# A change to a kernel

A Trainium2 kernel in raw Bass. Each change is traced through the code before it is run; then its result is given, and at the end why.

## The inputs

From the reference program:

~~~python
kernel_name = 'mk_xattn_seq_d2_seqx_r8_557a71'
~~~

The reference program's inputs, by name, type and shape:

~~~text
x: float32 [2, 512, 160]
ctx_2048: float32 [2, 154, 256]
fside_S_0: float32 [512]
L0_xattn_W_q: float32 [160, 160]
L0_xattn_W_k: float32 [256, 160]
L0_xattn_W_v: float32 [256, 160]
L0_xattn_W_k_ip: float32 [256, 160]
L0_xattn_W_v_ip: float32 [256, 160]
L0_xattn_W_out: float32 [160, 160]
L0_xattn_b_out: float32 [160]
L1_xattn_a1_wq: float32 [160, 1280]
L1_xattn_a1_wk: float32 [160, 1280]
L1_xattn_a1_wv: float32 [160, 1280]
L1_xattn_a1_wo: float32 [1280, 160]
L1_xattn_a1_bo: float32 [160]
L1_xattn_a2_wq: float32 [160, 1280]
L1_xattn_a2_wk: float32 [256, 1280]
L1_xattn_a2_wv: float32 [256, 1280]
L1_xattn_a2_wo: float32 [1280, 160]
L1_xattn_a2_bo: float32 [160]
L1_xattn_ff_w1: float32 [160, 1280]
L1_xattn_ff_b1: float32 [1280]
L1_xattn_ff_w2: float32 [640, 160]
L1_xattn_ff_b2: float32 [160]
L1_xattn_ln1_g: float32 [160]
L1_xattn_ln1_b: float32 [160]
L1_xattn_ln2_g: float32 [160]
L1_xattn_ln2_b: float32 [160]
L1_xattn_ln3_g: float32 [160]
L1_xattn_ln3_b: float32 [160]
~~~

## The kernel

This version passes the check below. Parts that the changes do not touch are left out, as marked.

~~~python
import concourse.bass as bass
from concourse import mybir
from contextlib import ExitStack
B, S, C = 2, 512, 160
T, E = 154, 256
NIP = 4
TT = T - NIP
HEADS = 20
P = 128
QT = S // P
NT = B * QT
N = B * S
CT = C - P
# ... lines 14 to 17 left out
PAIRS = HEADS // 2
G4 = HEADS // 4
FF = 4 * C
FCH = FF // P
# ... lines 22 to 29 left out
EPS_LN = 1e-5
TINY = 1e-30
SEM_SCALE = 0.5
def cross_attention_block_kernel(nc, A, out):
# ... lines 34 to 38 left out
    with ExitStack() as stack:
# ... lines 40 to 48 left out
        ident = sb("ident", [P, P])
        X = sb("X", [P, NT, C])
        nTm, nTt = sb("nTm", [P, N]), sb("nTt", [3 * CT, N])
        var, root = sb("var", [P, NT]), sb("root", [P, NT])
        bn6, mv, rstd = sb("bn6", [P, NT, 6]), sb("mv", [P, NT, 2]), sb("rstd", [P, NT])
        gcol = sb("gcol", [P, 12])
        scrap = sb("scrap", [P, 1])
# ... lines 56 to 104 left out
        XN = sb("XN", [P, NT, C + 2 * CT])
        nTh, nTl, nT3 = sb("nTh", [P, N], F32R), sb("nTl", [P, N], F32R), sb("nT3", [3 * CT, N], F32R)
# ... lines 107 to 143 left out
        by_act, by_dve = sem("by_act"), sem("by_dve")
        hi_ready = sem("hi_ready")
        dve_step = sem("dve_step")
# ... lines 147 to 149 left out
        square_ready, root_ready = sem("square_ready"), sem("root_ready")
# ... lines 151 to 167 left out
        def make(pe, name):
            k = index[name]
            if 8 <= k < index["n1_m0"]:
                taken(pe, USES[k - 8][0])
            return bank_of(name)
        def taken(eng, name):
            eng.wait_ge(by_act if USES[index[name]][1] == "act" else by_dve, count[name])
        def made(eng, name):
            eng.wait_ge(ps_ready, index[name] + 1)
            return bank_of(name)
# ... lines 178 to 182 left out
        xn_ready, xn3_ready, bias_added = sem("xn_ready"), sem("xn3_ready"), sem("bias_added")
        nh_ready, nl_ready = sem("nh_ready"), sem("nl_ready")
        names = ("raw", "rawo", "w", "wv", "wo", "s", "m", "p", "pt", "t", "ph", "pd", "pv", "rden", "rsp", "o",
                 "kh", "kc", "qh", "vh", "misc6", "misc7", "taken6", "taken7")
        at = [{n: sem(f"{n}_{kind}") for n in names} for kind in ("self", "cross")]
# ... lines 188 to 223 left out
        def finish(a, kind, ins):
            ins.then_inc(at[a][f"misc{ {n: bk for n, _, bk in MISC[a]}[kind] }"], 1)
# ... lines 226 to 229 left out
        def take(a, kind, ins):
            ins.then_inc(at[a][f"taken{ {n: bk for n, _, bk in MISC[a]}[kind] }"], 1)
        def gone(eng, a, i, v, kind):
            bk, n = shared(a, i, v, kind)
            reach(eng, at[a][f"taken{bk}"], n)
# ... lines 235 to 237 left out
        def _(sp):
# ... lines 239 to 249 left out
            for k in range(3):
                for j, v in enumerate(("g", "b")):
                    col = A[f"L1_xattn_ln{k + 1}_{v}"].rearrange("(c a) -> c a", a=1)
                    sp.dma_start(gcol[:, 4 * k + j:4 * k + j + 1], col[0:P, :]).then_inc(loaded_small, 16)
# ... lines 254 to 285 left out
            sp.wait_ge(xn_ready, 2 * B)
            ff1 = A["L1_xattn_ff_w1"]
            sp.dma_start(f1raw[:, :], ff1[0:P, :]).then_inc(ff_raw, 16)
            for k in range(3):
                sp.dma_start(f1rawt[k * CT:(k + 1) * CT, :], ff1[P:C, :]).then_inc(ff_raw, 16)
# ... lines 291 to 293 left out
            rows = out.rearrange("b (t p) c -> p (b t) c", p=P)
            for k, t in enumerate(range(0, NT, 3)):
                n = min(3, NT - t)
                sp.wait_ge(x_final, k + 1)
                sp.dma_start(rows[:, t:t + n, :], X[:, t:t + n, :]).then_inc(stored, 16)
            sp.wait_ge(stored, 16 * 3)
        @block.gpsimd
        def _(pool):
            steps = 0
# ... lines 303 to 307 left out
            def link(ins):
                nonlocal steps
                steps += 1
                ins.then_inc(pool_step, 1)
                pool.wait_ge(pool_step, steps)
# ... lines 313 to 321 left out
            pool.wait_ge(pool_step, steps)
# ... lines 323 to 328 left out
            for c in range(EC):
                pool.tensor_copy(ipR[:, c, :, :, :], cT[:, c, :, TT:T].rearrange("p b (h n) -> p b h n", h=1)
                                 .broadcast_to([P, B, HEADS, NIP])).then_inc(ip_ready, 1)
            for c in range(EC):
                for b in range(B):
                    pool.tensor_copy(cT4[:, c, b, :, 0:TTAIL],
                                     cT[:, c, b, P:T].rearrange("p (j n) -> p j n", j=1)
                                     .broadcast_to([P, 4, TTAIL])).then_inc(ip_ready, 1)
            def split_weights(names, q, before):
                for n in names:
                    pool.tensor_copy(wh[n][:, :], raw[n][:, :]).then_inc(q["w"], 1)
                    pool.tensor_copy(w3[n][:, :], rawt[n][0:3 * CT, :]).then_inc(q["w"], 1)
# ... lines 341 to 359 left out
            def queries0(i, n):
                if inside(i, 0, 1, QT):
# ... lines 362 to 366 left out
                    pool.tensor_copy(qs0[:, b, g, :], QT0[:, g, bass.ds(i * P + b * S, P)]).then_inc(q0_ready, 1)
# ... lines 368 to 396 left out
            pool.tensor_tensor(X[:, :, :], X[:, :, :], brow[:, 0:1, :].broadcast_to([P, NT, C]), ALU.add)\
                .then_inc(bias_added, 1)
# ... lines 399 to 403 left out
            def after_norm(k):
                pool.wait_ge(xn_ready, B * (k + 1))
                pool.tensor_tensor(X[:, :, :], X[:, :, :], brow[:, k + 1:k + 2, :].broadcast_to([P, NT, C]),
                                   ALU.add).then_inc(bias_added, 1)
            def spread(a, i, b):
# ... lines 409 to 415 left out
                pool.tensor_copy(rsp[:, :, :, :], rden[:, b, :, :].rearrange("p t (h o) -> p t h o", o=1)
                                 .broadcast_to([P, QT, 2, D1])).then_inc(q["rsp"], 1)
# ... lines 418 to 434 left out
            def value_weights2(i):
                if inside(i, 0, 1, PAIRS):
# ... lines 437 to 440 left out
                    for c, src in enumerate((raw, rawt)):
# ... lines 442 to 447 left out
            def ff_weights(i, n):
                if not isinstance(i, int) or i < PAIRS - 1:
# ... lines 450 to 455 left out
                elif n == 2:
                    pool.wait_ge(ff_w, 2)
                    low = slice(0, CT)
                    pool.tensor_tensor(f13[low, :], f1rawt[low, :], f13[low, :].bitcast(F32), ALU.subtract)\
                        .then_inc(ff_w, 1)
                else:
                    pool.tensor_tensor(f1l[:, :], f1raw[:, :], f1h[:, :].bitcast(F32), ALU.subtract)\
# ... lines 463 to 473 left out
                ff_weights(i, 3)
                tails2(i, 4)
                tails2(i, 5)
            bk, n = shared(0, PAIRS - 1, 0, "v")
# ... lines 478 to 486 stand in the diff
        def _(act):
            def copy(out_, in_, **kw):
                return act.activation(out_, in_, ACT.Copy, **kw)
            act.wait_ge(square_ready, 1)
            act.activation(ips[:, 3:4], ips[:, 1:2], ACT.Sqrt).then_inc(root_ready, 1)
            for c in range(EC):
                copy(cT[:, c, :, :], made(act, f"cT{c}")[:, 0:B * T].rearrange("p (b t) -> p b t", b=B))\
# ... lines 494 to 496 left out
            for h in range(B):
                copy(nTm[:, h * S:(h + 1) * S], made(act, f"x_m{h}")).then_inc(by_act, 1)
            for dst, src in [(wke[:, k, c, :, 0:24], wkv0[:, k, c, :]) for k in range(2) for c in range(EC)] + [
                    (wqe[:, :, 0:24], wq0[:, :]), (wqet[:, :, 0:24], wq0t[:, :])]:
                rows = src.shape[0]
                copy(dst.rearrange("p h (r d) -> p h r d", r=3),
                     src.rearrange("p (h r d) -> p h r d", r=1, d=D0)
                     .broadcast_to([rows, HEADS, 3, D0])).then_inc(spread_ready, 1)
            for b in range(B):
                ps = made(act, f"GV_{b}")
                copy(GV[:, b, :, 0:P], ps[:, 0:P].rearrange("p (h t) -> p h t", h=1).broadcast_to([P, HEADS, P]))
                copy(GV[:, b, :, P:TT], ps[:, P:TT].rearrange("p (h t) -> p h t", h=1)
                     .broadcast_to([P, HEADS, TXTAIL]), scale=2.0)
                copy(GV[:, b, :, TT:TT + D0], ps[:, TT:TT + C].rearrange("p (h d) -> p h d", d=D0))
                copy(GV[:, b, :, TT + D0:RHS], ps[:, TT + C:TT + C + NIP].rearrange("p (h n) -> p h n", h=1)
                     .broadcast_to([P, HEADS, NIP])).then_inc(by_act, 1)
            halves = [u[0] for u in USES if u[0][:3] in ("K0_", "Q0_")]
            for n, name in enumerate(halves):
                if n == G4:
                    for b in range(B):
                        ps = made(act, f"VT_{b}")
                        copy(VT0[:, b, :], ps[:, 0:4 * HEADS])
                        copy(VT0t[:, b, :], ps[0:CT, 4 * HEADS:8 * HEADS]).then_inc(by_act, 1)
                    for b in range(B):
                        copy(VW0[:, b, :], made(act, f"VW_{b}")[0:4 * HEADS, 0:C]).then_inc(by_act, 1)
                if n >= 2:
                    taken(act, halves[n - 2])
                cols = B * T if name[0] == "K" else 512
                copy(hi0[:, n % 2, 0:cols], made(act, name)[:, 0:cols],
                     scale=1.0 if name[0] == "K" else D0 ** -0.5).then_inc(hi_ready, 1)
            def exps0(i, k):
# ... lines 528 to 534 left out
                for j in range(4):
                    ins = act.activation(P0[:, k % 5, j, 0:TT],
                                         (bank01, bank23)[k % 2][:, j // 2, j % 2 * T:j % 2 * T + TT],
                                         ACT.Exp, bias=nmax0[:, k % 5, j:j + 1],
                                         accum_out=den0[:, v % B, 4 * g + j:4 * g + j + 1])
                ins.then_inc(p0_ready, 1)
            def evac0(i, k):
# ... lines 542 to 545 left out
                copy(PT0[:, k % 2, :, :], bank45[:, 0, :].rearrange("p (j s) -> p j s", j=4))
                copy(PT0t[:, k % 2, :], bank45[:, 1, 0:P]).then_inc(pt0_ready, 1)
# ... lines 548 to 555 left out
            act.wait_ge(square_ready, 2)
            act.activation(h1[:, :, :], h3[:, :, :], ACT.Sqrt).then_inc(root_ready, 1)
            for b in range(B):
                cols, t = slice(b * S, (b + 1) * S), slice(b * QT, (b + 1) * QT)
                copy(nTm[:, cols], made(act, f"TX_m{b}")).then_inc(by_act, 1)
                copy(nTt[0:CT, cols], made(act, f"TX_t{b}")[0:CT, :]).then_inc(by_act, 1)
                act.wait_ge(f_ready, b + 1)
# ... lines 563 to 586 stand in the diff
                if not isinstance(i, int) or i > 0:
                    arrived(act, a, i, v, "outb")
                copy(wo[:, :], raw["o"][:, :]).then_inc(q["wo"], 1)
            def spread_sums(a, i, v):
                unit = i * B + v + (0 if a == 1 else -1)
# ... lines 592 to 598 stand in the diff
                if not inside(i, v + ahead, B, UNITS):
                    return
                b = (v + ahead) % B
                ps = arrived(act, 0, i, v, kind)
                if kind == "k":
                    copy(kS[0:64, b, 0, :], ps[0:64, :])
                    copy(kS[64:P, b, 1, :], ps[64:P, :]).then_inc(q["kh"], 1)
                elif kind == "q":
                    copy(qS[0:64, b, 0, :], ps[0:64, :], scale=D1 ** -0.5)
                    copy(qS[64:P, b, 1, :], ps[64:P, :], scale=D1 ** -0.5).then_inc(q["qh"], 1)
                else:
# ... lines 610 to 612 left out
                    copy(vH[:, b, 0, :, 0:64], ps[:, :, 0:64])
                    copy(vH[:, b, 1, :, 64:P], ps[:, :, 64:P]).then_inc(q["vh"], 1)
            def copy_keys(i, v, h):
# ... lines 616 to 619 left out
                own, other = (slice(0, 64), slice(64, P)) if h == 0 else (slice(64, P), slice(0, 64))
                copy(kS[other, b, h, :], kS[own, b, h, :]).then_inc(q["kc"], 1)
            def exp1(i, k):
# ... lines 623 to 629 left out
                act.activation(pr[:, k // 4 % 2, k % 4, :], bank[k % 2], ACT.Exp,
                               bias=nmax[:, k // 4 % 2, k % 4:k % 4 + 1],
                               accum_out=den[:, k // 8 % B, k % 4, k // 4 % 2:k // 4 % 2 + 1]).then_inc(q["p"], 1)
            def high_p(i, k):
                reach(act, q["t"], i * 16 + k + 1)
                reach(act, q["pv"], i * 16 + k - 3)
                copy(pH[:, k % 4, :], bank[2 + k % 2]).then_inc(q["ph"], 1)
            def self_attention(i):
                for k in range(16):
# ... lines 639 to 641 left out
                        high1(i, v, STEPS1[step])
                    if step < 2:
                        copy_keys(i, v, step)
                    if step == 2 and v == 1:
                        out_weights(0, i, 0)
# ... lines 647 to 652 stand in the diff
            copy_keys(0, -1, 1)
            exp1(0, 0)
            exp1(0, 1)
            high1(0, -1, "v")
            for k in range(2, 5):
# ... lines 658 to 665 stand in the diff
                    return
                half = k % 2
                reach(act, r["t"], i * 4 + k - 1)
                if half == 0:
                    reach(act, r["rden"], i * B + k // 2 - 1)
                for j in range(2):
                    reach(act, r["m"], i * 8 + 2 * k + j + 1)
                    for h in range(2):
                        ins = act.activation(P2[:, k % 2, 2 * j + h, 0:T], bank[j][:, h * T:(h + 1) * T],
                                             ACT.Exp, bias=nmax2[:, k % 2, 2 * j + h:2 * j + h + 1],
                                             accum_out=den[:, k // 2 % B, 2 * half + j, h:h + 1])
                    ins.then_inc(r["p"], 1)
            def high2(i, v, kind):
# ... lines 679 to 682 left out
                if kind == "k":
                    copy(k2H[0:64, b, 0, :], ps[0:64, 0:T])
                    copy(k2H[64:P, b, 1, :], ps[64:P, 0:T]).then_inc(r["kh"], 1)
                else:
                    copy(q2H[:, b, :], ps, scale=D1 ** -0.5).then_inc(r["qh"], 1)
# ... lines 688 to 693 stand in the diff
                        if k == 1:
                            out_weights(1, i, 0)
# ... lines 696 to 707 stand in the diff
                    reach(act, ff_hid, (c - 2) * B + h + 1)
                    act.activation(gel[:, c % 2, h * S:(h + 1) * S], bank[2 + h], ACT.Gelu,
                                   bias=b1col[:, FCH + c:FCH + c + 1]).then_inc(ff_gel, 1)
        @block.vector
        def _(dve):
            steps = 0
            def link(ins):
                nonlocal steps
                steps += 1
                ins.then_inc(dve_step, 1)
                dve.wait_ge(dve_step, steps)
            link(dve.memset(KB0[:, 0:3, :, :, :].bitcast(F32), 0.0))
            dve.wait_ge(loaded_ctx, 96)
            link(dve.tensor_tensor_reduce(out=ipj[:, :], in0=ipn[:, :], in1=ipn[:, :], scale=1.0, scalar=0.0,
                                          op0=ALU.mult, op1=ALU.add, accum_out=ips[:, 0:1]))
            dve.tensor_scalar(ips[:, 1:2], ips[:, 0:1], TINY, None, ALU.max).then_inc(square_ready, 1)
            dve.wait_ge(root_ready, 1)
            link(dve.tensor_scalar(ips[:, 1:2], ips[:, 3:4], EPS_NORM, None, ALU.max))
            link(dve.reciprocal(ips[:, 2:3], ips[:, 1:2]))
            dve.tensor_scalar(ipj[:, :], ipn[:, :], ips[:, 2:3], None, ALU.mult).then_inc(s_ipn, 1)
            dve.wait_ge(masks_ready, 1)
            heads = ident[:, :].rearrange("p (j r) -> p j r", j=4)
            link(dve.tensor_reduce(low_q[:, :], heads[:, :, 16:24], AX.XY, ALU.add))
            link(dve.tensor_reduce(low_k[:, :], heads[:, :, 8:16], AX.XY, ALU.add))
            dve.tensor_scalar(lows_q[:, :], low_q[:, :], D0 ** -0.5, None, ALU.mult).then_inc(dve_step, 1)
            steps += 1
            link(dve.tensor_scalar(sign_q[:, :], low_q[:, :], -2.0, 1.0, ALU.mult, ALU.add))
            link(dve.tensor_scalar(sign_k[:, :], low_k[:, :], -2.0, 1.0, ALU.mult, ALU.add))
            for h in range(B):
                dve.tensor_copy(nTt[0:CT, h * S:(h + 1) * S], made(dve, f"x_t{h}")[0:CT, :]).then_inc(by_dve, 1)
            dve.tensor_copy(ipT[:, :, :], made(dve, "ipT")[:, 0:EC * B * NIP].rearrange("p (c n) -> p c n", c=EC))\
                .then_inc(by_dve, 1)
            dve.wait_ge(masks_ready, 4)
            for b in range(B):
                ps = made(dve, f"GVt_{b}")
# ... lines 743 to 751 left out
                ins.then_inc(by_dve, 1)
            for b in range(B):
                dve.tensor_tensor(VB0[:, b, :], made(dve, f"VB_{b}")[0:4 * HEADS, 0:C], bmask[:, :], ALU.mult)\
                    .then_inc(by_dve, 1)
            dve.wait_ge(masks_ready, 6)
            for n, (name, _) in enumerate([u for u in USES if u[0][:3] in ("K0_", "Q0_")]):
# ... lines 758 to 760 left out
                if name[0] == "K":
# ... lines 762 to 769 left out
                    ins.then_inc(by_dve, 1)
                else:
# ... lines 772 to 774 left out
                    dve.scalar_tensor_tensor(out=QT0[:, g, h * S:(h + 1) * S], in0=ps, scalar=lows_q[:, 0:1],
                                             in1=tm0[:, n % 2, :], op0=ALU.mult, op1=ALU.add).then_inc(by_dve, 1)
# ... lines 777 to 788 left out
            def norms0(i, k):
                b, g = k // G4, k % G4
                for j in range(4):
# ... lines 792 to 794 left out
                    dve.tensor_tensor_reduce(out=P0[:, k % 5, j, 0:TT], in0=u[:, 0:TT], in1=P0[:, k % 5, j, 0:TT],
                                             scale=1.0, scalar=0.0, op0=ALU.mult, op1=ALU.add,
# ... lines 797 to 813 left out
            dve.tensor_scalar(h3[:, :, :], sq, TINY, None, ALU.max).then_inc(square_ready, 1)
            link(dve.reciprocal(h2[:, :, :], sums))
            batches = [slice(b * QT, (b + 1) * QT) for b in range(B)]
            def wide(t, k, n):
                return t[:, k, :].rearrange("p t (h o) -> p t h o", o=1).broadcast_to([P, QT, HEADS, n])
            for k in batches:
                dve.tensor_tensor(TX[:, k, :, :], text[:, k], wide(h2, k, D0), ALU.mult).then_inc(tx_ready, 1)
            dve.wait_ge(root_ready, 2)
            dve.wait_ge(tx_ready, B)
            link(dve.scalar_tensor_tensor(out=h2[:, :, :], in0=sums, scalar=EPS_NORM, in1=h1[:, :, :],
                                          op0=ALU.mult, op1=ALU.max))
            link(dve.reciprocal(h1[:, :, :], h2[:, :, :]))
            for k in batches:
                link(dve.tensor_tensor(f1[:, k, :, :], dots[:, k], wide(h1, k, NIP), ALU.mult))
                link(dve.scalar_tensor_tensor(out=f2[:, k, :, :], in0=f1[:, k, :, :], scalar=SEM_SCALE,
                                              in1=simg[:, k], op0=ALU.mult, op1=ALU.add))
                link(dve.tensor_reduce(h2[:, k, :], f2[:, k, :, :], AX.X, ALU.max))
                dve.tensor_tensor(f1[:, k, :, :], f2[:, k, :, :], wide(h2, k, NIP), ALU.subtract).then_inc(f_ready, 1)
            dve.wait_ge(loaded_small, 16 * SMALL)
            for b, k in enumerate(batches):
                dve.wait_ge(fe_ready, b + 1)
                link(dve.tensor_reduce(h1[:, k, :], f2[:, k, :, :], AX.X, ALU.add))
                link(dve.reciprocal(h2[:, k, :], h1[:, k, :]))
                link(dve.tensor_tensor(h3[:, k, :], h2[:, k, :], smask[:, :].rearrange("p (t o) -> p t o", o=1)
                                       .broadcast_to([P, QT, HEADS]), ALU.mult))
                dve.tensor_tensor(f1[:, k, :, :], f2[:, k, :, :], wide(h3, k, NIP), ALU.mult).then_inc(fn_ready, 1)
            dve.wait_ge(bias_added, 1)
            for k in range(4):
                dve.tensor_tensor(X[:, 2 * k:2 * k + 2, :], X[:, 2 * k:2 * k + 2, :],
# ... lines 843 to 880 stand in the diff
                    return
                t = (v - 1) % B * QT + 2 * half
                take(a, kind, dve.tensor_tensor(X[:, t:t + 2, :], X[:, t:t + 2, :],
                                                arrived(dve, a, i, v, kind)[:, 0:2 * C]
                                                .rearrange("p (t c) -> p t c", t=2), ALU.add))
            def inverse_sums(a, i, v):
                q = at[a]
                per = 16 if a == 0 else 8
# ... lines 889 to 895 stand in the diff
                ahead = 2 if kind == "k" else 1
                if not inside(i, v + ahead, B, UNITS):
                    return
                b = (v + ahead) % B
                ps = arrived(dve, 0, i, v, kind)
                reach(dve, q[kind + "h"], i * B + v + ahead + 1)
                if kind == "k":
                    dve.wait_ge(zeroed, 1)
                    dve.tensor_tensor(kL[0:64, b, 0, :], ps[0:64, :], kS[0:64, b, 0, :].bitcast(F32), ALU.subtract)
                    ins = dve.tensor_tensor(kL[64:P, b, 1, :], ps[64:P, :], kS[64:P, b, 1, :].bitcast(F32),
                                            ALU.subtract)
                elif kind == "q":
                    dve.scalar_tensor_tensor(out=qS[64:P, b, 0, :], in0=ps[0:64, :], scalar=D1 ** -0.5,
                                             in1=qS[0:64, b, 0, :].bitcast(F32), op0=ALU.mult, op1=ALU.subtract)
                    ins = dve.scalar_tensor_tensor(out=qS[0:64, b, 1, :], in0=ps[64:P, :], scalar=D1 ** -0.5,
                                                   in1=qS[64:P, b, 1, :].bitcast(F32), op0=ALU.mult,
                                                   op1=ALU.subtract)
                else:
                    ps = ps.rearrange("p (k d) -> p k d", k=KC)
                    for h in range(2):
                        c = slice(64 * h, 64 * h + 64)
                        ins = dve.tensor_tensor(vL[:, b, h, :, c], ps[:, :, c], vH[:, b, h, :, c].bitcast(F32),
                                                ALU.subtract)
# ... lines 919 to 925 left out
            def low_p(i, k):
                reach(dve, q["ph"], i * 16 + k + 1)
                dve.tensor_tensor(pL[:, k % 4, :], bank[2 + k % 2], pH[:, k % 4, :].bitcast(F32), ALU.subtract)\
                    .then_inc(q["pd"], 1)
            def scale_out1(i, v):
                if not inside(i, v - 1, B, UNITS):
                    return
                gone(dve, 0, i, v, "sums")
                reach(dve, q["pv"], i * 16 + 8 * v)
                b = (v - 1) % B
                dve.tensor_tensor(oT[:, b, :], bank[4 + b], rbs[:, :], ALU.mult).then_inc(q["o"], 1)
            def self_attention(i):
                for k in range(16):
# ... lines 939 to 941 left out
                    if step in STEPS1:
                        low1(i, v, STEPS1[step])
                    if step == 4:
                        scale_out1(i, v)
# ... lines 946 to 951 stand in the diff
            max1(0, 1)
            low1(0, -1, "v")
            for k in range(2, 5):
# ... lines 955 to 966 stand in the diff
                    return
                for j in range(2):
                    reach(dve, r["s"], i * 8 + 2 * k + j + 1)
                    dve.tensor_reduce(nmax2[:, k % 2, 2 * j:2 * j + 2],
# ... lines 971 to 979 left out
            def values2(i, v):
# ... lines 981 to 987 left out
                for j in range(2):
                    for h in range(2):
                        rows = slice(64 * j + 32 * h, 64 * j + 32 * h + 32)
                        ins = dve.tensor_copy(vZ2t[rows, b, j, 64 * h:64 * h + 64],
                                              ps[rows, P + 64 * h:P + 64 * h + 64])
                take(1, "v", ins)
            def low2(i, v, kind):
# ... lines 995 to 999 left out
                if kind == "k":
                    dve.tensor_tensor(k2L[0:64, b, 0, :], ps[0:64, 0:T], k2H[0:64, b, 0, :].bitcast(F32),
                                      ALU.subtract)
                    ins = dve.tensor_tensor(k2L[64:P, b, 1, :], ps[64:P, 0:T], k2H[64:P, b, 1, :].bitcast(F32),
                                            ALU.subtract)
                else:
                    ins = dve.scalar_tensor_tensor(out=q2L[:, b, :], in0=ps, scalar=D1 ** -0.5,
                                                   in1=q2H[:, b, :].bitcast(F32), op0=ALU.mult, op1=ALU.subtract)
                take(1, kind, ins)
            def scale_out2(i, v):
                gone(dve, 1, i, v, "sums")
                reach(dve, r["pv"], i * 4 + 2 * v + 2)
                dve.tensor_tensor(oT[:, v, :], bank[5], rbs[:, :], ALU.mult).then_inc(r["o"], 1)
            def cross_attention(i):
                for k in range(4):
                    v = k // 2
                    max2(i, k + 2)
                    evac2(i, k + 1)
                    if k % 2 == 0:
                        values2(i, v)
# ... lines 1020 to 1031 stand in the diff
            low2(0, -1, "q")
# ... lines 1033 to 1043 stand in the diff
                    reach(dve, ff_a, c * B + h + 1)
                    reach(dve, ff_gel, c * B + h + 1)
                    reach(dve, ff_out, (c - 2) * B + h + 1)
                    cols = slice(h * S, (h + 1) * S)
                    dve.scalar_tensor_tensor(out=hid[:, c % 2, cols], in0=bank[h], scalar=b1col[:, c:c + 1],
                                             in1=gel[:, c % 2, cols], op0=ALU.add, op1=ALU.mult).then_inc(ff_hid, 1)
            for k, t in enumerate(range(0, NT, 3)):
                n = min(3, NT - t)
                reach(dve, ff_out, (FCH - 1) * B + (t + n - 1) // QT + 1)
                dve.tensor_tensor(X[:, t:t + n, :], X[:, t:t + n, :],
                                  bank[4 + k][:, 0:n * C].rearrange("p (t c) -> p t c", t=n), ALU.add)\
                    .then_inc(x_final, 1)
        @block.tensor
        def _(pe):
            def done(ins):
                ins.then_inc(ps_ready, 1)
            pe.wait_ge(masks_ready, 1)
            pe.wait_ge(loaded_ctx, 96)
            for c in range(EC):
                ps = make(pe, f"cT{c}")
                for b in range(B):
                    pe.transpose(ps[:, b * T:b * T + P], cm[:, b, c * P:(c + 1) * P], ident[:, :])
                    ins = pe.transpose(ps[:, b * T + P:(b + 1) * T], ct[:, b, c * P:(c + 1) * P],
                                       ident[0:TTAIL, 0:TTAIL])
                done(ins)
            def turn(src, kind):
                for part, cols in (("m", slice(0, P)), ("t", slice(P, C))):
                    for h in range(B):
                        ps = make(pe, f"{kind}_{part}{h}")
                        for t in range(QT):
                            ins = pe.transpose(ps[0:cols.stop - cols.start, t * P:(t + 1) * P],
                                               src[:, h * QT + t, cols], ident[:, :])
                        done(ins)
# ... lines 1077 to 1125 left out
            for b in range(B):
                cols = slice(b * S, (b + 1) * S)
# ... lines 1128 to 1144 left out
            def turn0(i, k):
# ... lines 1146 to 1152 left out
                pe.transpose(bank45[:, 1, 0:P], P0t[:, k % 2, :, :], ident[:, :]).then_inc(t0_ready, 1)
# ... lines 1154 to 1175 left out
            for b in range(B):
                pe.wait_ge(tx_ready, b + 1)
                for part, lo, hi in (("m", 0, P), ("t", P, C)):
                    ps = make(pe, f"TX_{part}{b}")
                    for t in range(QT):
                        tx = TX[:, b * QT + t, :, :].rearrange("p h d -> p (h d)")
                        ins = pe.transpose(ps[0:hi - lo, t * P:(t + 1) * P], tx[:, lo:hi], ident[:, :])
                    done(ins)
            outs = []
            for k in range(4):
                ps = make(pe, f"out_{k}")
                outs.append(ps)
                taken(pe, f"TX_t{k // 2}")
                for j in range(2):
                    t, o = slice((2 * k + j) * P, (2 * k + j + 1) * P), ps[:, j * C:(j + 1) * C]
                    pe.matmul(o, nTm[:, t], wo0[:, :], start=(j == 0), stop=False, skip_group_check=True)
                    pe.matmul(o, nTt[0:CT, t], wo0t[:, :], start=False, stop=False, skip_group_check=True)
            for b in range(B):
                pe.wait_ge(fn_ready, b + 1)
                ps = make(pe, f"F_{b}")
                for t in range(QT):
                    ins = pe.transpose(ps[0:4 * HEADS, t * P:(t + 1) * P],
                                       f1[:, b * QT + t, :, :].rearrange("p h n -> p (h n)"), ident[:, :])
                done(ins)
            for k in range(4):
                taken(pe, f"F_{k // 2}")
                for j in range(2):
                    t = slice((2 * k + j) * P, (2 * k + j + 1) * P)
# ... lines 1204 to 1219 stand in the diff
            def by_weights(ps, high, low, third, cols):
                pe.matmul(ps, high, nTh[:, cols], start=True, stop=False)
                pe.matmul(ps, low, nTh[:, cols], start=False, stop=False)
                pe.matmul(ps, high, nTl[:, cols], start=False, stop=False)
                return pe.matmul(ps, third, nT3[:, cols], start=False, stop=True)
            def spread_sums(a, i, v):
                ps = use(pe, a, i, v, "sums")
                reach(pe, at[a]["rsp"], i * B + v + (0 if a == 0 else 1))
                for t in range(QT):
                    ins = pe.transpose(ps[:, t * P:(t + 1) * P], rsp[:, t, :, :], ident[:, :])
                finish(a, "sums", ins)
            def project(a, i, v, half):
                if not inside(i, v - 1, B, UNITS):
                    return
                kind, b = ("outa", "outb")[half], (v - 1) % B
                ps = use(pe, a, i, v, kind)
                reach(pe, at[a]["o"], i * B + v)
                if v == 1:
                    reach(pe, at[a]["wo"], i + 1)
                for j in range(2):
                    t = 2 * half + j
# ... lines 1241 to 1247 stand in the diff
                if not inside(i, v + ahead, B, UNITS):
                    return
                b = (v + ahead) % B
                if kind == "k" and b == 0:
                    reach(pe, q["w"], (i + (v + 2) // 2) * 12 + 12)
                ps = use(pe, 0, i, v, kind)
                if kind != "v":
                    ins = by_weights(ps, wh[kind][:, :], wl[kind][:, :], w3[kind][:, :], slice(b * S, (b + 1) * S))
                else:
                    for k in range(KC):
                        o, cols = ps[:, k * P:(k + 1) * P], slice(b * S + k * P, b * S + (k + 1) * P)
                        pe.matmul(o, nTh[:, cols], wh["v"][:, :], start=(k == 0), stop=False, skip_group_check=True)
                        pe.matmul(o, nTh[:, cols], wl["v"][:, :], start=False, stop=False, skip_group_check=True)
                        pe.matmul(o, nTl[:, cols], wh["v"][:, :], start=False, stop=False, skip_group_check=True)
                        ins = pe.matmul(o, nT3[:, cols], w3["v"][:, :], start=False, stop=True,
                                        skip_group_check=True)
                finish(0, kind, ins)
            def scores1(i, k):
# ... lines 1266 to 1268 left out
                if k % 8 == 0:
                    v = k // 8
                    gone(pe, 0, i, v - 2, "k")
                    gone(pe, 0, i, v - 1, "q")
# ... lines 1273 to 1278 left out
            def turn1(i, k):
# ... lines 1280 to 1282 left out
                for t in range(QT):
                    ins = pe.transpose(bank[2 + k % 2][:, t * P:(t + 1) * P],
                                       pr[:, k // 4 % 2, t, k % 4 * P:(k % 4 + 1) * P], ident[:, :])
                ins.then_inc(q["t"], 1)
            def mix1(i, k):
# ... lines 1288 to 1290 left out
                if k % 8 == 0:
                    reach(pe, q["o"], i * B + k // 8 - 1)
                    gone(pe, 0, i, k // 8 - 1, "v")
# ... lines 1294 to 1313 left out
            turned(1, 1)
            scores1(0, 0)
            scores1(0, 1)
            inputs1(0, -1, "v")
            for k in range(2, 5):
                scores1(0, k)
# ... lines 1320 to 1330 stand in the diff
                    return
                b = v % B
                if kind == "k" and b == 0:
                    reach(pe, r["w"], (i + (v + 2) // 2) * 6 + 6)
# ... lines 1335 to 1338 left out
                else:
                    ins = by_weights(ps, wh["q"][:, :], wl["q"][:, :], w3["q"][:, :], slice(b * S, (b + 1) * S))
# ... lines 1341 to 1354 left out
            def scores2(i, k):
# ... lines 1356 to 1358 left out
                if half == 0:
                    gone(pe, 1, i, k // 2 - 2, "k")
                    gone(pe, 1, i, k // 2 - 2, "q")
                for j in range(2):
                    reach(pe, r["p"], i * 8 + 2 * k + j - 1)
                    o, t = bank[j][:, 0:2 * T], 2 * half + j
                    cols = slice(t * P, (t + 1) * P)
                    pe.matmul(o, q2H[:, b, cols], k2H[:, b, :, :], start=True, stop=False)
                    pe.matmul(o, q2H[:, b, cols], k2L[:, b, :, :], start=False, stop=False)
                    pe.matmul(o, q2L[:, b, cols], k2H[:, b, :, :], start=False, stop=True).then_inc(r["s"], 1)
# ... lines 1369 to 1378 left out
            def turn_tails2(i, k):
# ... lines 1380 to 1383 left out
                pe.transpose(bank[4][:, 0:P], P2t[:, k % 2, :, :], ident[:, :]).then_inc(r["t"], 1)
            def mix2(i, k):
                b, half = k // 2, k % 2
                if half == 0:
                    reach(pe, r["o"], i * B + b)
                    gone(pe, 1, i, b - 1, "v")
# ... lines 1390 to 1398 left out
            def cross_attention(i):
                for k in range(4):
# ... lines 1401 to 1409 left out
                    else:
                        keys_queries2(i, v, "k")
                        turn_tails2(i, k + 1)
                        keys_queries2(i, v, "q")
                        mix2(i, k)
# ... lines 1415 to 1420 stand in the diff
            keys_queries2(0, -1, "k")
            keys_queries2(0, -1, "q")
            scores2(0, 1)
# ... lines 1424 to 1432 stand in the diff
                for h in range(B):
                    reach(pe, free, (c - 1) * B + h + 1)
                    w_ = slice(s * FF + c * P, s * FF + (c + 1) * P)
                    by_weights(bank[2 * s + h], f1h[:, w_], f1l[:, w_], f13[:, w_], slice(h * S, (h + 1) * S))\
                        .then_inc(made_sem, 1)
            def ff_back(c):
                for t in range(NT):
# ... lines 1440 to 1454 left out
def kernel(**inputs):
# ... lines 1456 to 1465 left out
    result = nc.dram_tensor("result", (B, S, C), _mybir.dt.float32, kind="ExternalOutput").ap()
# ... lines 1467 to 1469 left out
~~~

## The check

Each version is built for the chip and then run in the instruction-level simulator with its race detector on. The run must end, and the outputs must be finite and agree with the reference within bounds. A version can fail by a data race, a semaphore race, a deadlock, NaN or inf, wrong values, a read of memory that it has not written, or a refusal by the build. The simulator fills memory that was never written with NaN and refuses most reads of bytes that still belong to an earlier tile. The race detector takes semaphore waits and drains, with what follows from them, as order. Queue order serves between TensorE's matmuls and transposes, except in the row-tile case below; on another engine it does not order a compute instruction's write after an earlier compute instruction's read, whatever the distance. It also counts as data races, when nothing orders them, two engines on one PSUM bank and 32-partition quadrant, reads included; two matmuls from different row tiles of one tiling mode into one bank and quadrant; and two Pool instructions in which different Q7 cores both read or both write the same 16 partitions, the cores being counted from each operand's start partition. A wait on an engine's compute instruction covers its earlier compute instructions. Most reads of SBUF or PSUM bytes last written under another tensor's name are refused, padding included.

## Change 1, to the kernel above

~~~diff
--- before.py
+++ after.py
@@ -478,9 +478,9 @@
             hold(q[f"misc{bk}"], n)
             weights2(0)
             value_weights2(0)
-            after_norm(1)
             tails2(0, 0)
             tails2(0, 1)
+            after_norm(1)
             sweep(pool, PAIRS, cross_attention)
             after_norm(2)
         @block.scalar
@@ -563,24 +563,24 @@
                 act.activation(f2[:, t, :, :], f1[:, t, :, :], ACT.Exp).then_inc(fe_ready, 1)
             for b in range(B):
                 copy(FT[:, b * S:(b + 1) * S], made(act, f"F_{b}")[0:4 * HEADS, :]).then_inc(by_act, 1)
-            def norm_out(n):
-                act.wait_ge(square_ready, n + 2)
-                act.activation(root[:, :], var[:, :], ACT.Sqrt).then_inc(root_ready, 1)
-                act.activation(scrap[:, :], ident[:, 0:1], ACT.Exp if n < 3 else ACT.Gelu)
-                for b in range(B):
-                    act.wait_ge(xn_ready, B * (n - 1) + b + 1)
-                    t = slice(b * QT, (b + 1) * QT)
-                    copy(XN[:, t, C:C + 2 * CT].rearrange("p t (r c) -> p t r c", r=2),
-                         XN[:, t, P:C].rearrange("p t (r c) -> p t r c", r=1).broadcast_to([P, QT, 2, CT]))\
-                        .then_inc(xn3_ready, 1)
+            def norm_root(n, b):
+                act.wait_ge(square_ready, 2 + B * (n - 1) + b + 1)
+                k = slice(b * QT, (b + 1) * QT)
+                act.activation(root[:, k], var[:, k], ACT.Sqrt).then_inc(root_ready, 1)
+                if b == B - 1:
+                    act.activation(scrap[:, :], ident[:, 0:1], ACT.Exp if n < 3 else ACT.Gelu)
+            def norm_high(n, b):
+                act.wait_ge(xn_ready, B * (n - 1) + b + 1)
+                t, cols = slice(b * QT, (b + 1) * QT), slice(b * S, (b + 1) * S)
+                copy(XN[:, t, C:C + 2 * CT].rearrange("p t (r c) -> p t r c", r=2),
+                     XN[:, t, P:C].rearrange("p t (r c) -> p t r c", r=1).broadcast_to([P, QT, 2, CT]))\
+                    .then_inc(xn3_ready, 1)
                 if n == 1:
                     act.wait_ge(loaded_small, 16 * SMALL)
-                for b in range(B):
-                    cols = slice(b * S, (b + 1) * S)
-                    for part, high, rows, c in (("m", nTh, P, 4 * n - 4), ("t", nT3, 3 * CT, 4 * n - 2)):
-                        act.activation(high[0:rows, cols], made(act, f"n{n}_{part}{b}")[0:rows, :], ACT.Identity,
-                                       scale=gcol[0:rows, c:c + 1], bias=gcol[0:rows, c + 1:c + 2])\
-                            .then_inc(nh_ready, 1)
+                for part, high, rows, c in (("m", nTh, P, 4 * n - 4), ("t", nT3, 3 * CT, 4 * n - 2)):
+                    act.activation(high[0:rows, cols], made(act, f"n{n}_{part}{b}")[0:rows, :], ACT.Identity,
+                                   scale=gcol[0:rows, c:c + 1], bias=gcol[0:rows, c + 1:c + 2])\
+                        .then_inc(nh_ready, 1)
             def out_weights(a, i, v):
                 q = at[a]
                 reach(act, q["rawo"], i * 16 + 16)
@@ -592,7 +592,10 @@
                 ps = arrived(act, a, i, v, "sums")
                 reach(act, at[a]["o"], unit)
                 take(a, "sums", copy(rbs[:, :], ps))
-            norm_out(1)
+            for b in range(B):
+                norm_root(1, b)
+            for b in range(B):
+                norm_high(1, b)
             q = at[0]
             def high1(i, v, kind):
                 ahead = 2 if kind == "k" else 1
@@ -647,6 +650,8 @@
                     if step == 3 and inside(i, v - 1, B, UNITS):
                         spread_sums(0, i, v)
                     exp1(i, k + 5)
+                    if k == 14 and isinstance(i, int) and i == PAIRS - 1:
+                        norm_root(2, 0)
             high1(0, -2, "k")
             high1(0, -1, "q")
             copy_keys(0, -1, 0)
@@ -658,8 +663,9 @@
                 exp1(0, k)
             high1(0, -1, "k")
             sweep(act, PAIRS, self_attention)
+            norm_high(2, 0)
             spread_sums(0, PAIRS, 0)
-            norm_out(2)
+            norm_root(2, 1)
             r = at[1]
             def exps2(i, k):
                 if not inside(i, k, 4, 4 * PAIRS):
@@ -688,6 +694,8 @@
             def cross_attention(i):
                 for k in range(4):
                     exps2(i, k + 2)
+                    if k == 2 and isinstance(i, int) and i == PAIRS - 1:
+                        norm_root(3, 0)
                     if k % 2:
                         high2(i, k // 2, "k")
                         high2(i, k // 2, "q")
@@ -696,12 +704,15 @@
                         spread_sums(1, i, k // 2)
             high2(0, -2, "k")
             high2(0, -2, "q")
+            norm_high(2, 1)
             exps2(0, 0)
             high2(0, -1, "k")
             high2(0, -1, "q")
             exps2(0, 1)
             sweep(act, PAIRS, cross_attention)
-            norm_out(3)
+            norm_high(3, 0)
+            norm_root(3, 1)
+            norm_high(3, 1)
             for c in range(FCH):
                 for h in range(B):
                     reach(act, ff_g, c * B + h + 1)
@@ -843,38 +854,37 @@
                                   made(dve, f"out_{k}")[:, 0:2 * C].rearrange("p (t c) -> p t c", t=2), ALU.add)\
                     .then_inc(by_dve, 1)
             taken(dve, "out_3")
-            norms = 0
-            def norm():
-                nonlocal steps, norms
-                for t in range(NT):
+            def norm_rows(n, b):
+                nonlocal steps
+                tiles = range(b * QT, (b + 1) * QT)
+                k = slice(b * QT, (b + 1) * QT)
+                for t in tiles:
                     dve.bn_stats(bn6[:, t, :], X[:, t, :]).then_inc(dve_step, 1)
-                for t in range(NT):
-                    dve.wait_ge(dve_step, steps + t + 1)
+                for m, t in enumerate(tiles):
+                    dve.wait_ge(dve_step, steps + m + 1)
                     dve.bn_aggr(mv[:, t, :], bn6[:, t, :]).then_inc(dve_step, 1)
-                steps += 2 * NT
+                steps += 2 * QT
                 dve.wait_ge(dve_step, steps)
-                dve.tensor_scalar(var[:, :], mv[:, :, 1], EPS_LN, None, ALU.add).then_inc(square_ready, 1)
-                norms += 1
-                dve.wait_ge(root_ready, 2 + norms)
-                link(dve.reciprocal(rstd[:, :], root[:, :]))
-                for t in range(NT):
+                dve.tensor_scalar(var[:, k], mv[:, k, 1], EPS_LN, None, ALU.add).then_inc(square_ready, 1)
+                dve.wait_ge(root_ready, 2 + B * (n - 1) + b + 1)
+                link(dve.reciprocal(rstd[:, k], root[:, k]))
+                for t in tiles:
                     ins = dve.tensor_scalar(XN[:, t, 0:C], X[:, t, :], mv[:, t, 0:1], rstd[:, t:t + 1],
                                             ALU.subtract, ALU.mult)
-                    if t % QT == QT - 1:
-                        ins.then_inc(xn_ready, 1)
+                ins.then_inc(xn_ready, 1)
+            def norm_split(n, b):
                 low = slice(2 * CT, 3 * CT)
-                for b in range(B):
-                    cols = slice(b * S, (b + 1) * S)
-                    for m, (part, full, high, dst, rows) in enumerate((("m", nTm, nTh, nTl, slice(0, P)),
-                                                                       ("t", nTt, nT3, nT3, low))):
-                        ps = made(dve, f"n{norms}_{part}{b}")
-                        c = 4 * norms - 4 + 2 * m
-                        dve.wait_ge(nh_ready, 4 * (norms - 1) + 2 * b + m + 1)
-                        dve.tensor_scalar(full[rows, cols], ps[rows, :], gcol[rows, c:c + 1],
-                                          gcol[rows, c + 1:c + 2], ALU.mult, ALU.add).then_inc(by_dve, 1)
-                        taken(dve, f"n{norms}_{part}{b}")
-                        dve.tensor_tensor(dst[rows, cols], full[rows, cols], high[rows, cols].bitcast(F32),
-                                          ALU.subtract).then_inc(nl_ready, 1)
+                cols = slice(b * S, (b + 1) * S)
+                for m, (part, full, high, dst, rows) in enumerate((("m", nTm, nTh, nTl, slice(0, P)),
+                                                                   ("t", nTt, nT3, nT3, low))):
+                    ps = made(dve, f"n{n}_{part}{b}")
+                    c = 4 * n - 4 + 2 * m
+                    dve.wait_ge(nh_ready, 4 * (n - 1) + 2 * b + m + 1)
+                    dve.tensor_scalar(full[rows, cols], ps[rows, :], gcol[rows, c:c + 1],
+                                      gcol[rows, c + 1:c + 2], ALU.mult, ALU.add).then_inc(by_dve, 1)
+                    taken(dve, f"n{n}_{part}{b}")
+                    dve.tensor_tensor(dst[rows, cols], full[rows, cols], high[rows, cols].bitcast(F32),
+                                      ALU.subtract).then_inc(nl_ready, 1)
             def add_out(a, i, v, half):
                 kind = ("outa", "outb")[half]
                 if not inside(i, v - 1, B, UNITS):
@@ -889,7 +899,10 @@
                 reach(dve, q["p"], i * per + per // 2 * (v + 1))
                 reach(dve, q["rsp"], i * B + v - 1)
                 dve.reciprocal(rden[:, v, :, :], den[:, v, :, :]).then_inc(q["rden"], 1)
-            norm()
+            for b in range(B):
+                norm_rows(1, b)
+            for b in range(B):
+                norm_split(1, b)
             dve.wait_ge(bias_added, 2)
             q = at[0]
             def low1(i, v, kind):
@@ -946,6 +959,8 @@
                         inverse_sums(0, i, v)
                     if step in (5, 6):
                         add_out(0, i, v, step - 5)
+                    if k == 14 and isinstance(i, int) and i == PAIRS - 1:
+                        norm_rows(2, 0)
             low1(0, -2, "k")
             low1(0, -1, "q")
             max1(0, 0)
@@ -955,12 +970,12 @@
                 max1(0, k)
             low1(0, -1, "k")
             sweep(dve, PAIRS, self_attention)
+            norm_split(2, 0)
             scale_out1(PAIRS, 0)
             add_out(0, PAIRS, 0, 0)
             add_out(0, PAIRS, 0, 1)
             gone(dve, 0, PAIRS, 0, "outb")
-            norm()
-            dve.wait_ge(bias_added, 3)
+            norm_rows(2, 1)
             r = at[1]
             def max2(i, k):
                 if not inside(i, k, 4, 4 * PAIRS):
@@ -1020,12 +1035,16 @@
                         inverse_sums(1, i, v)
                         add_out(1, i, v, 0)
                         add_out(1, i, v, 1)
+                        if k == 2 and isinstance(i, int) and i == PAIRS - 1:
+                            norm_rows(3, 0)
                     else:
                         low2(i, v, "k")
                         low2(i, v, "q")
                         scale_out2(i, v)
             low2(0, -2, "k")
             low2(0, -2, "q")
+            norm_split(2, 1)
+            dve.wait_ge(bias_added, 3)
             values2(0, -1)
             max2(0, 0)
             low2(0, -1, "k")
@@ -1033,11 +1052,13 @@
             max2(0, 1)
             evac2(0, 0)
             sweep(dve, PAIRS, cross_attention)
+            norm_split(3, 0)
             add_out(1, PAIRS, 0, 0)
             add_out(1, PAIRS, 0, 1)
             gone(dve, 1, PAIRS, 0, "outb")
             gone(dve, 1, PAIRS, 0, "outa")
-            norm()
+            norm_rows(3, 1)
+            norm_split(3, 1)
             dve.wait_ge(bias_added, 4)
             for c in range(FCH):
                 for h in range(B):
@@ -1204,16 +1225,14 @@
                     ins = pe.matmul(outs[k][:, j * C:(j + 1) * C], FT[:, t], VW0[:, k // 2, :], start=False,
                                     stop=True, skip_group_check=True)
                 done(ins)
-            def turn_norm(n):
-                for b in range(B):
-                    for part, cols in (("m", slice(0, P)), ("t", slice(P, C + 2 * CT))):
-                        ps = make(pe, f"n{n}_{part}{b}")
-                        pe.wait_ge(xn_ready if part == "m" else xn3_ready, B * (n - 1) + b + 1)
-                        for t in range(QT):
-                            ins = pe.transpose(ps[0:cols.stop - cols.start, t * P:(t + 1) * P],
-                                               XN[:, b * QT + t, cols], ident[:, :])
-                        done(ins)
-                turned(n, 0)
+            def turn_norm(n, b):
+                for part, cols in (("m", slice(0, P)), ("t", slice(P, C + 2 * CT))):
+                    ps = make(pe, f"n{n}_{part}{b}")
+                    pe.wait_ge(xn_ready if part == "m" else xn3_ready, B * (n - 1) + b + 1)
+                    for t in range(QT):
+                        ins = pe.transpose(ps[0:cols.stop - cols.start, t * P:(t + 1) * P],
+                                           XN[:, b * QT + t, cols], ident[:, :])
+                    done(ins)
             def turned(n, b):
                 taken(pe, f"n{n}_t{b}")
                 pe.wait_ge(nl_ready, 4 * (n - 1) + 2 * (b + 1))
@@ -1241,7 +1260,9 @@
                     ins = pe.matmul(ps[:, j * C:(j + 1) * C], oT[:, b, t * P:(t + 1) * P], wo[:, :],
                                     start=True, stop=True)
                 finish(a, kind, ins)
-            turn_norm(1)
+            for b in range(B):
+                turn_norm(1, b)
+            turned(1, 0)
             q = at[0]
             def inputs1(i, v, kind):
                 ahead = 2 if kind == "k" else 1
@@ -1320,11 +1341,14 @@
             inputs1(0, -1, "k")
             sweep(pe, PAIRS, self_attention)
             mix1(PAIRS - 1, 14)
+            turn_norm(2, 0)
             mix1(PAIRS - 1, 15)
             spread_sums(0, PAIRS, 0)
             project(0, PAIRS, 0, 0)
             project(0, PAIRS, 0, 1)
-            turn_norm(2)
+            gone(pe, 0, PAIRS, 0, "outa")
+            gone(pe, 0, PAIRS, 0, "outb")
+            turned(2, 0)
             r = at[1]
             def keys_queries2(i, v, kind):
                 if not inside(i, v + 2, B, UNITS):
@@ -1415,6 +1439,7 @@
                         spread_sums(1, i, v)
             keys_queries2(0, -2, "k")
             keys_queries2(0, -2, "q")
+            turn_norm(2, 1)
             turned(2, 1)
             values2(0, -1)
             scores2(0, 0)
@@ -1424,9 +1449,10 @@
             turn2(0, 0)
             turn_tails2(0, 0)
             sweep(pe, PAIRS, cross_attention)
+            turn_norm(3, 0)
             project(1, PAIRS, 0, 0)
             project(1, PAIRS, 0, 1)
-            turn_norm(3)
+            turn_norm(3, 1)
             turned(3, 1)
             pe.wait_ge(ff_w, 4)
             def ff_in(c, s, made_sem, free):
~~~

### Trace

1. The diff, in order.
 - Pool: `after_norm(1)` moves behind `tails2(0, 0)` and `tails2(0, 1)`. Touches `X`, `bias_added`, `xn_ready`.
 - Act: `norm_out(n)` is split into `norm_root(n, b)` (`root`, `var` columns of one batch; `square_ready`, `root_ready`) and `norm_high(n, b)` (`XN` tail copies, `nTh`, `nT3`; `xn3_ready`, `nh_ready`).
 - Act calls: `norm_root(2, 0)` inside self attention at k == 14 of the last pair, `norm_root(3, 0)` inside cross attention at k == 2. The rest are spread around the sweeps.
 - Vector: `norm()` is split into `norm_rows(n, b)` (`bn6`, `mv`, `var`, `rstd`, `XN`, `dve_step`) and `norm_split(n, b)` (`nTm`, `nTl`, `nTt`, `nT3`, `by_dve`, `nl_ready`).
 - Vector calls: `norm_rows(2, 0)` right after `add_out` at k == 14, `norm_rows(3, 0)` right after the `add_out` pair at k == 2. The wait on `bias_added` 3 moves behind `norm_split(2, 1)`.
 - PE: `turn_norm(n, b)` handles one batch. `turn_norm(2, 0)` sits between `mix1(..., 14)` and `mix1(..., 15)`, `turn_norm(3, 0)` before the final projections. `gone` waits are added, and `turned(n, 0)` is called explicitly except for n = 3.

2. Semaphore counts. `square_ready` stands at 2 before the first norm. With B = 2 the act waits are 3, 4 for n = 1, 5, 6 for n = 2, 7, 8 for n = 3. The Vector side adds one per (n, b) in the order (1,0), (1,1), (2,0), (2,1), (3,0), (3,1). `root_ready` follows the same numbers. `xn_ready` receives one per batch, so `B * (n - 1) + b + 1` runs 1 to 6. The counts agree.

3. `nh_ready` and `nl_ready`: each batch adds two, in the order m, t. For n = 2, b = 1, m = 1 the Vector wait is 4 + 2 + 1 + 1 = 8, which is act's eighth increment. `turned(3, 1)` waits for `nl_ready` 12, and that contains batch 0 of norm 3, so the vanished `turned(3, 0)` loses nothing. Closed.

4. `ps_ready` order. PE makes m0, t0, m1, t1 for each norm, as before. Between `turn_norm(2, 0)` and `turn_norm(2, 1)` the printed PE work signals through `finish`, not `done`. Order kept.

5. `dve_step`: `norm_rows` adds QT = 4 for `bn_stats`, 4 for `bn_aggr`, and `steps += 2 * QT` is 8; `bn_aggr` number m waits for `steps + m + 1`. Then `link` adds one for the reciprocal. The sums match, and the isinstance guard keeps these absolute counts out of a runtime loop.

6. Reuse of `var`, `mv`, `rstd` for the next norm. The last previous reads of `rstd` and `mv` are the `XN` tensor_scalar instructions. `norm_split` then executes `taken(dve, ...)`, a wait on a later Vector instruction, which covers them. Act's read of `var` precedes its `root_ready` increment. No fault here.

7. Can `turn_norm(2, 0)` deadlock? PE waits for `xn_ready` 3. Vector reaches it after its k = 14 work and after act's `root_ready`, which act gives at its own k = 14 after `exp1(i, 19)`. The outb projection of batch 0 is issued by PE during v = 1, ahead of `mix1(..., 14)`. No printed line needs PE to pass the turn first. The banks of `n2_m0` and `n2_t0` are in left-out lines, so their overlap with `bank[2]`, `bank[3]` or the mixes cannot be judged.

8. Which data does `norm_rows(2, 0)` read? `dve.bn_stats(bn6[:, t, :], X[:, t, :])` for t = 0, 1, 2, 3. Who wrote those last? In the last pair, v = 1 has steps 5 and 6 at k = 13 and k = 14. `t = (v - 1) % B * QT + 2 * half` gives t = 0 at k = 13 and t = 2 at k = 14. So at k = 14 `add_out(0, 9, 1, 1)` writes `X[:, 2:4, :]`, and the very next printed statement is `norm_rows(2, 0)`.

9. Is there a wait between that write and the reads of X[:, 2] and X[:, 3]? `add_out` ends in `take(a, kind, dve.tensor_tensor(...))`, and `take` is only `ins.then_inc(at[a][f"taken..."], 1)`. Inside `norm_rows` the four `bn_stats` are issued first, each with `.then_inc(dve_step, 1)` and no wait. The first wait, `dve.wait_ge(dve_step, steps + m + 1)`, comes after all of them. `arrived(dve, ...)` stands before the addition and cannot cover it.

10. Does queue order close it? The Trainium skill's VectorE page states that the DRAIN does not make a same-engine read-after-write safe: with no semaphore, a consumer was measured reading the tail of the previous output stale. The check takes waits and drains as order, and between compute instructions it grants queue order only to TensorE's matmuls and transposes, except in the row-tile case. The old code held `gone(dve, 0, PAIRS, 0, "outb")` between the last addition and `norm()`, and `taken(dve, "out_3")` does the same for norm 1. The new place has no such line. The write of X[:, 2:4] and the `bn_stats` reads are unordered on every schedule.

11. The same pattern recurs in cross attention: `add_out(1, i, v, 1)` at k == 2 (v = 1, t = 2) is followed at once by `norm_rows(3, 0)`. For batch 1, `gone(...)` still precedes `norm_rows(2, 1)` and `norm_rows(3, 1)`, so those are ordered.

12. Pool and `X`: `after_norm(1)` waits for `xn_ready` 4, so both batches are normalised before the bias addition, and Vector waits for `bias_added` 3 before the cross additions. Closed.

13. Weighing: counts, reuse and the bias order hold, and the printed lines show no cycle. The unguarded read of `X[:, 2:4]` after the Vector addition follows from printed lines on every schedule, in the last self-attention pair, and is met before its twin in cross attention. The forecast is a data race reported on `X`.

Verdict before the run: it fails with a data race (chance of passing: 8 in 100).

### Result

The version failed with a data race.

~~~text
RaceCondition: Single-core race (core 0)
READ(X) without proper synchronization with prior op WRITE(X) which is DVE instruction #1142, but this READ is only synchronized with DVE instructions through #1139.
Prior Instruction I-3231 : DVE TensorTensor wait:S[misc6_self]>=59 out=[dt.float32@X_set:[[1280, 128], [1, 320]]] in=[dt.float32@X_set:[[1280, 128], [1, 320]], dt.float32@bank67_set:[[1024, 128], [1, 320]]] op=AluOpType.add  update:S[taken6_self]++1
Current Instruction I-3236 : DVE BNStats out=[dt.float32@bn6_set:[[48, 128], [1, 6]]] in=[dt.float32@X_set:[[1280, 128], [1, 160]]]  update:S[dve_step]++1
~~~

## Trying a fix

Steps 8 to 10 found it: DVE #1142, adding two tiles of X and raising taken6_self, precedes BNStats I-3236, synchronized only through #1139. The repair needs a wait or an explicit drain that covers that addition before norm_rows(2, 0); step 11's twin before norm_rows(3, 0) needs the same.

~~~diff
--- before.py
+++ after.py
@@ -961,4 +961,5 @@
                         add_out(0, i, v, step - 5)
                     if k == 14 and isinstance(i, int) and i == PAIRS - 1:
+                        gone(dve, 0, i, v, "outb")
                         norm_rows(2, 0)
             low1(0, -2, "k")
@@ -1037,4 +1038,6 @@
                         add_out(1, i, v, 1)
                         if k == 2 and isinstance(i, int) and i == PAIRS - 1:
+                            gone(dve, 1, i, v, "outb")
+                            gone(dve, 1, i, v, "outa")
                             norm_rows(3, 0)
                     else:
~~~

Each gone waits for the taken count that the addition just issued raises, and a wait on it covers the earlier additions to X. The awaited instructions are already in the Vector queue and no count changes, so no deadlock should follow. The self wait uses the same i and v as add_out. The remaining risk is a second fault hidden by the first, likeliest in the left-out bank assignments around turn_norm(2, 0); the printed lines otherwise favour a pass. Chance of passing: 83 in 100.

The patched version deadlocked.

~~~text
DeadlockException: Deadlock detected!
simulate(): machine quiescent with 47 timeline(s) still parked — deadlock:
  core 0 I-1924: parked on DeviceAcquire { device: Engine { engine: Activation, component: WAIT_STAGE }, role: OTHER, parts: DeviceParts { mask: 65535, mode: 0 } }
  core 0 I-1924: parked on SemWait { wait: SyncWait { sync_type: semaphore, id: 167, ant_name: Some("m_cross"), wait_mode: sem_ge_imm, wait_value: Some(1), wait_reg: None }, receive_overhead_ns: 8 }
  core 0 I-1925: parked on DeviceAcquire { device: Engine { engine: Activation, component: WAIT_STAGE }, role: OTHER, parts: DeviceParts { mask: 65535, mode: 0 } }
  core 0 I-1927: parked on DeviceAcquire { device: Engine { engine: Activation, component: WAIT_STAGE }, role: OTHER, parts: DeviceParts { mask: 65535, mode: 0 } }
[cut]
~~~

### A second try, on top of the first

The race on X is no longer reported; a deadlock that it hid now shows. The message, cut after four lines, parks Activation instruction I-1924 on m_cross >= 1. That is the wait on r["m"] in exps2(0, 0), which likely max2(0, 0) raises. Vector reaches max2 only after dve.wait_ge(bias_added, 3), whose third increment is Pool's after_norm(1). Change 1 put that call behind tails2(0, 0) and tails2(0, 1), whose bodies are left out; they likely wait for the exponentials of exps2(0, 0) and exps2(0, 1). The cycle is then Act, Vector, Pool, Act. The moved Pool line set it off. The repair tried here issues after_norm(1) before the tails: it needs only xn_ready 4, given by norm_rows(2, 1) ahead of max2. Moving the Vector wait later would likely also do, but would drop order that later Vector work may use.

~~~diff
--- before.py
+++ after.py
@@ -479,7 +479,7 @@
             weights2(0)
             value_weights2(0)
+            after_norm(1)
             tails2(0, 0)
             tails2(0, 1)
-            after_norm(1)
             sweep(pool, PAIRS, cross_attention)
             after_norm(2)
~~~

after_norm(1) then waits only for xn_ready 4, which norm_rows(2, 1) raises before any cross exponential, so bias_added 3 arrives before Vector needs it and the cycle opens. Pool returns to its order before the change, no count moves, and the split norms and both gone repairs stay. A further fault may hide in the cross sweep or in left-out bank assignments of norm 3, which the stopped run did not reach; the printed lines show none. Chance of passing: 82 in 100.

The patched version passed the check.

The pass confirms the two patches together: the `gone` waits cure the race, and moving `after_norm(1)` forward opens the cycle; it was not run on a chip. The bodies of `tails2` were guessed at, and the cross waits were not tested alone. There the wait on "outa" is more order than needed, since the one on "outb" covers the earlier addition. Given up is only Pool's new order; the split norms stay.

## Why change 1 failed

The check orders Vector instructions only by waits and drains, and `take` only increments. Before the change, `gone(dve, 0, PAIRS, 0, "outb")` and its cross twins stood ahead of `norm()`.

The second fault breaks another rule: a wait must not stand ahead of work that its own increment depends on. Vector's wait for `bias_added` 3 stands ahead of `max2(0, 0)`, and the change put `after_norm(1)` behind the tails. The tails likely wait for exponentials that need `max2`. Before the change Pool gave that increment first. The pass after moving this one call bears the cycle out.

Harm of the race on a chip is unclear: the Trainium skill's VectorE page measures stale same-engine reads without a semaphore, but says one intervening Vector op removes them, and here `bn_stats` of tiles 0 and 1 stand between the k = 14 addition and the read of tile 2.

The trace in hindsight. The forecast was right, and steps 8 to 10 decided it. Step 12 closes the bias order too early, and step 13 repeats it: step 1 lists both the Pool move and the moved wait for `bias_added` 3, but step 12 asks only about order on `X`, not whether Vector's wait can end. The runs showed the deadlock that the race hid. The body of `tails2` is left out, so the trace could have named this only as a risk.

Step 10 leaves out that the VectorE page says one intervening Vector op removes the stale read, so its evidence is weaker for the chip than for the check. Steps 8 and 9 settle on `X[:, 2:4]`, but the addition at k = 13 to `X[:, 0:2]` is just as unguarded against the first two `bn_stats`. The message does not print the tiles. Its two instructions, I-3231 and I-3236, are five numbers apart, while the last `bn_stats` is the fourth instruction behind the k = 14 addition. If the numbers follow the Vector queue, the reported write is therefore the one at k = 13; the missing wait is the same. Step 7 left the banks open; the patched version keeps the same PE order and passes, which settles that doubt in the simulator. The twin in step 11 was patched but not run on its own.

To carry over. When a block is moved behind a write of its inputs on the same engine's queue, TensorE's apart, check that the completion wait which stood ahead of it moved along, here the `gone` wait before the first `bn_stats` of `X`. When the instruction that raises a semaphore moves later, check that nothing now ahead of it needs work behind a wait on that semaphore, here `bias_added` 3.
